# A change to a kernel

A Trainium2 kernel in raw Bass. Each change is traced through the code before it is run; then its result is given, and at the end why.

## The inputs

From the reference program:

~~~python
kernel_name = 'mk_cond_seq_d2_seqx_r2_1871d7'
~~~

The reference program's inputs, by name, type and shape:

~~~text
x: float32 [8, 512, 576]
cond_1152: float32 [8, 576]
L0_cond_W_qkv: float32 [576, 1728]
L0_cond_b_qkv: float32 [1728]
L0_cond_W_proj: float32 [576, 576]
L0_cond_b_proj: float32 [576]
L0_cond_W_fc1: float32 [576, 2304]
L0_cond_b_fc1: float32 [2304]
L0_cond_W_fc2: float32 [2304, 576]
L0_cond_b_fc2: float32 [576]
L0_cond_W_ada: float32 [576, 3456]
L0_cond_b_ada: float32 [3456]
L1_cond_P: float32 [576, 64]
L1_cond_W: float32 [2016, 576]
L1_cond_b: float32 [2016]
~~~

## The kernel

This version passes the check below. Parts that the changes do not touch are left out, as marked.

~~~python
import concourse.bass as bass
import numpy as np
from concourse import mybir
from contextlib import ExitStack
BATCH, TOKENS, C = 8, 512, 576
HEADS = 16
HD = C // HEADS
FF = 4 * C
RANK = 64
PAR = 128
KT = 4
REM = C - KT * PAR
HALF = C // 2
# ... lines 14 to 31 left out
def pieces(t):
    out = []
    col = t * PAR
    while col < (t + 1) * PAR:
        block, row = divmod(col, HD)
# ... lines 37 to 69 left out
    if unit[0] in ("tr", "p"):
# ... lines 71 to 105 left out
def build(nc, x, cond_t, w_ada, b_ada, w_qk, b_qk, w_v, b_v, w_proj, b_proj, w_fc1, b_fc1, w_fc2,
# ... lines 107 to 109 left out
    every = ExitStack()
    def sem(name):
        return every.enter_context(nc.semaphore(name))
    def sb(ctx, name, shape, dt=fp32):
        return ctx.enter_context(nc.sbuf_tensor(name, shape, dt))
    def f32(ap):
        return ap.bitcast(fp32)
    def alone(engine):
        engine.nop(nofuse=True)
    with every:
        PB = [every.enter_context(nc.psum_tensor(f"bank{i}", [PAR, 512], fp32)) for i in range(8)]
        ident = sb(every, "ident", [PAR, PAR])
# ... lines 122 to 168 left out
        STAGES = [(src, dst, n, t) for src, dst, n in SPLITS for t in range(KT + 1)]
# ... lines 170 to 173 left out
        def statistics(dve, b, tt):
            if tt == 0:
                dve.wait_ge(x_in, 16 * (b + 1))
            for half in range(2):
                dve.bn_stats(stats[:, tt, half, :], xln[:, tt, half * HALF:(half + 1) * HALF]).then_inc(st_done, 1)
# ... lines 179 to 187 left out
        def normalise(dve, b, tt):
            dve.wait_ge(rstd_step, 2 * b + 2)
            dve.tensor_scalar(xln[:, tt, :], xln[:, tt, :], mv[:, tt, 0:1], rstd[:, 1, tt:tt + 1],
                              ALU.subtract, ALU.mult).then_inc(ln_norm, 1)
        with nc.Block() as block:
# ... lines 193 to 211 left out
            def _(pool):
                load_x(pool, 0)
                pool.memset(ident[:, :], 0.0).then_inc(const_ready, 1)
# ... lines 215 to 224 left out
                for i, (src, dst, n, t) in enumerate(STAGES):
# ... lines 226 to 230 left out
                    pool.dma_start(stage[i % 3][0:rows, 0:n], src[t * PAR:t * PAR + rows, :]).then_inc(stage_in[i % 3], 16)
# ... lines 232 to 234 left out
            def _(act):
                act.wait_ge(cond_in, 16)
                act.activation(siluT[:, :, :], cond[:, :, :], ACT.Silu).then_inc(silu_done, 1)
                for i, (src, dst, n, t) in enumerate(STAGES):
                    rows = PAR if t < KT else REM
                    act.wait_ge(stage_in[i % 3], 16 * (i // 3 + 1))
                    act.activation(dst[0:rows, t if t < KT else 2 * KT, :], stage[i % 3][0:rows, 0:n], ACT.Copy).then_inc(hi_done, 1)
                act.wait_ge(hi_done, len(STAGES))
                act.activation(wlast[0:REM, :], f32(wp[0:REM, 2 * KT, :]), ACT.Copy).then_inc(wlast_done, 1)
            @block.vector
            def _(dve):
# ... lines 246 to 250 left out
                for t in range(KT + 1):
                    dve.tensor_scalar(bvb[:, t, :], bvb[:, t, :], bv[:, t:t + 1], None, ALU.mult).then_inc(bvb_done, 1)
                dve.wait_ge(g_mm, 1)
                dve.wait_ge(const_ready, 6)
                dve.tensor_copy(chol[:, 0:RANK], PB[5][0:RANK, 0:RANK]).then_inc(chol_init, 1)
                dve.tensor_copy(chol[:, RANK:2 * RANK], ident[0:RANK, 0:RANK]).then_inc(chol_init, 1)
# ... lines 257 to 259 left out
                def split_lo(i):
                    src, dst, n, t = STAGES[i]
                    dve.wait_ge(hi_done, i + 1)
                    if t < KT:
                        dve.tensor_tensor(dst[:, KT + t, :], stage[i % 3][:, 0:n], f32(dst[:, t, :]), ALU.subtract).then_inc(lo_done, 1)
                    else:
                        dve.tensor_tensor(dst[REM:PAR, 2 * KT, :], stage[i % 3][0:REM, 0:n], f32(dst[0:REM, 2 * KT, :]), ALU.subtract).then_inc(lo_done, 1)
                dve.wait_ge(bada_in, 16)
                for i, (c0, n) in enumerate(ADA_CHUNKS):
                    dve.wait_ge(ada_mm, i + 1)
                    dve.tensor_tensor(ada[:, c0:c0 + n], PB[i % 2][0:BATCH, 0:n], bada[:, c0:c0 + n], ALU.add).then_inc(ada_rows, 1)
# ... lines 271 to 284 left out
                for half in range(2):
                    dve.tensor_tensor(beff[:, half * HALF:(half + 1) * HALF], PB[2 + half][:, 0:HALF],
                                      bproj[:, half * HALF:(half + 1) * HALF], ALU.add).then_inc(beff_done, 1)
# ... lines 288 to 292 left out
                dve.tensor_tensor(wlast[96:97, :], beff[96:97, :], f32(bhi[96:97, :]), ALU.subtract).then_inc(beff_done, 1)
# ... lines 294 to 354 left out
        G, M, S, O = PB[0:2], PB[2:4], PB[4:6], PB[6]
# ... lines 356 to 390 left out
        with nc.Block() as block:
# ... lines 392 to 412 left out
            def _(pool):
# ... lines 414 to 419 left out
                def mask_row(k, base, matrix):
                    pool.wait_ge(elim, base + 1)
                    alone(pool)
                    pool.tensor_copy(onehot[:, :], ident[0:RANK, bass.ds(k, 1)]).then_inc(elim, 1)
# ... lines 424 to 427 left out
                    pool.tensor_scalar(masked[:, 0:matrix.shape[1]], matrix[:, :], onehot[:, :], None, ALU.mult).then_inc(row_masked, 1)
                def cholesky_mask(k):
                    mask_row(k, k * CHOLESKY_OPS, chol)
                def cholesky_step(k, b, h):
# ... lines 432 to 438 left out
                    pool.tensor_scalar(factor[:, :], column[:, :], inv[:, :], neg[:, :], ALU.mult, ALU.mult).then_inc(elim, 1)
                    pool.wait_ge(elim, base + 4)
                    alone(pool)
                    pool.tensor_scalar(masked[:, :], prow[:, :], factor[:, :], None, ALU.mult).then_inc(elim, 1)
                    pool.wait_ge(elim, base + 5)
                    pool.tensor_tensor(chol[:, :], chol[:, :], masked[:, :], ALU.add).then_inc(elim, 1)
                def turn_to_signs():
# ... lines 446 to 450 left out
                    pool.tensor_scalar(lu[:, :], chol[:, 2 * RANK:3 * RANK], invroot[:, :], None, ALU.mult).then_inc(elim, 1)
# ... lines 452 to 454 left out
                def sign_step(k, b, h):
# ... lines 456 to 462 left out
                    pool.tensor_scalar(sign[:, :], pivot[:, :], 0.0, -2.0, ALU.is_ge, ALU.mult).then_inc(elim, 1)
# ... lines 464 to 467 left out
                    pool.tensor_tensor(inv[:, :], pivot[:, :], sign[:, :], ALU.subtract).then_inc(elim, 1)
                    pool.wait_ge(elim, base + 5)
                    pool.tensor_tensor(inv[:, :], inv[:, :], minus1[:, :], ALU.pow).then_inc(elim, 1)
                    pool.tensor_tensor(placed[:, :], onehot[:, :], sign[:, :], ALU.mult).then_inc(elim, 1)
                    pool.wait_ge(elim, base + 7)
                    pool.tensor_tensor(scol[:, :], scol[:, :], placed[:, :], ALU.add).then_inc(elim, 1)
                    pool.tensor_scalar(factor[:, :], column[:, :], inv[:, :], neg[:, :], ALU.mult, ALU.mult).then_inc(elim, 1)
                    pool.wait_ge(elim, base + 9)
                    alone(pool)
                    pool.tensor_scalar(rows, prow[:, 0:RANK], factor[:, :], None, ALU.mult).then_inc(elim, 1)
# ... lines 478 to 492 left out
                def divide(b, n):
# ... lines 494 to 503 left out
                    pool.tensor_tensor(head, oraw[h % 2][:, :, :], recip[h % 2][:, :].unsqueeze(2).to_broadcast([PAR, TT, HD]), ALU.mult).then_inc(o_norm, 1)
# ... lines 505 to 543 left out
            def _(act):
                act.sem_inc(ot_done, 1)
                act.sem_inc(mrow_done, 1)
                def hT_his(it, f):
                    act.wait_ge(modulated, (it + 1) * (KT + 1) + f + 1)
                    bank = G[g_bank(it, ("ln", f))]
                    if f < KT:
                        act.activation(hT[:, f, :], bank[:, :], ACT.Copy).then_inc(hT_hi, 1)
                    else:
                        act.activation(hT[0:REM, 2 * KT, :], bank[0:REM, :], ACT.Copy).then_inc(hT_hi, 1)
                        act.activation(hT[REM:PAR, 2 * KT, :], bank[0:REM, :], ACT.Copy).then_inc(hT_hi, 1)
                def v_his(it, half, tt):
                    u = ("v", half, tt)
                    act.wait_ge(g_full, g_use(it, u) + 1)
                    act.activation(vv[:, tt, 8 * half:8 * half + 8, 0:HD], G[g_bank(it, u)][:, 0:HALF].rearrange("p (h d) -> p h d", d=HD), ACT.Copy).then_inc(v_hi, 1)
                def qk_his(it, t):
# ... lines 560 to 566 left out
                    act.activation(qkhi[t % 2][:, :], G[g_bank(it, u)][:, :], ACT.Identity, bias=bqk[:, t:t + 1]).then_inc(qk_hi, 1)
                def a_his(it, qt):
# ... lines 569 to 571 left out
                    act.activation(aT[:, 0:KT, :], XA, ACT.Copy).then_inc(a_hi, 1)
                    act.wait_ge(g_full, g_use(it, u) + 1)
                    act.activation(aT[0:REM, 2 * KT, :], G[g][0:REM, 0:PAR], ACT.Copy).then_inc(a_hi, 1)
                    act.activation(aT[REM:PAR, 2 * KT, :], G[g][0:REM, 0:PAR], ACT.Copy).then_inc(a_hi, 1)
# ... lines 576 to 583 left out
                def take_o(b, n):
# ... lines 585 to 587 left out
                    act.activation(ots[(n // TT - 1) % 2][:, :], O[0:2 * HD + 1, :], ACT.Copy).then_inc(ot_done, 1)
                def copy_mrow(b, h):
# ... lines 590 to 592 left out
                    act.activation(mrow[h % 2][:, :], XM, ACT.Copy).then_inc(mrow_done, 1)
# ... lines 594 to 596 left out
                def move_early(b):
# ... lines 598 to 600 left out
                    act.activation(oo[:, :, 0:EARLY * HD], early[:, :, :], ACT.Copy).then_inc(early_moved, 1)
# ... lines 602 to 624 left out
            def _(dve):
# ... lines 626 to 635 left out
                def modulate(it, f):
                    rows = PAR if f < KT else REM
                    bank = G[g_bank(it, ("ln", f))][0:rows, :]
                    dve.wait_ge(g_full, g_use(it, ("ln", f)) + 1)
                    dve.tensor_scalar(bank, bank, adaT[0:rows, 1, f, bass.ds(it + 1, 1)], adaT[0:rows, 0, f, bass.ds(it + 1, 1)],
                                      ALU.mult, ALU.add).then_inc(modulated, 1)
                def hT_los(it, f):
# ... lines 643 to 646 left out
                    dve.tensor_tensor(part, G[g_bank(it, ("ln", f))][0:rows, :], f32(hi), ALU.subtract).then_inc(g_free, 1)
                def v_los(it, half, tt):
# ... lines 649 to 651 left out
                    dve.tensor_tensor(heads[:, :, HD + 1:2 * HD + 1], G[g_bank(it, u)][:, 0:HALF].rearrange("p (h d) -> p h d", d=HD),
                                      f32(heads[:, :, 0:HD]), ALU.subtract).then_inc(g_free, 1)
                def qk_los(it, t):
                    u = ("qk", t)
                    dve.wait_ge(qk_hi, (it + shift(u)) * QK_TILES + t + 1)
                    dve.scalar_tensor_tensor(qklo[t % 2][:, :], G[g_bank(it, u)][:, :], bqk[:, t:t + 1], f32(qkhi[t % 2][:, :]),
                                             ALU.add, ALU.subtract).then_inc(g_free, 1)
                def a_los(it, qt):
                    g = g_bank(it, ("tr", qt))
                    dve.wait_ge(a_hi, 3 * ((it - 1) * TT + qt) + 1)
                    dve.tensor_tensor(aT[:, KT:2 * KT, :], XA, f32(aT[:, 0:KT, :]), ALU.subtract).then_inc(ax_free, 1)
                    dve.wait_ge(a_hi, 3 * ((it - 1) * TT + qt) + 3)
                    dve.tensor_tensor(aT[0:REM, A_PARTS - 1, :], G[g][0:REM, 0:PAR], f32(aT[0:REM, 2 * KT, :]),
                                      ALU.subtract).then_inc(g_free, 1)
                def gated(it, qt, half):
# ... lines 667 to 670 left out
                    cols = slice(half * HALF, (half + 1) * HALF)
                    dve.wait_ge(g_full, g_use(it, u) + 1)
                    dve.tensor_tensor(xo[qt % 2][:, cols], G[g_bank(it, u)][:, 0:HALF], gate[:, cols], ALU.mult).then_inc(g_free, 1)
                def take_row(it, h):
                    u = ("el", h)
                    dve.wait_ge(g_full, g_use(it, u) + 1)
                    dve.tensor_copy(prow[:, :], G[g_bank(it, u)][0:RANK, 0:3 * RANK]).then_inc(g_free, 1)
# ... lines 678 to 682 left out
                def p_los(b, n):
# ... lines 684 to 687 left out
                    dve.tensor_tensor(plo[n % 2][:, :], pf[n % 2][:, :], f32(phi[n % 2][:, :]), ALU.subtract).then_inc(p_lo, 1)
# ... lines 689 to 727 left out
            def _(pe):
# ... lines 729 to 744 left out
                def v_tile(it, half, tt, part):
# ... lines 746 to 748 left out
                    for (w, a, rows), first, last in halves(part, FULL_PASSES):
                        mm = pe.matmul(G[g_bank(it, u)][:, 0:HALF], hT[0:rows, a, tt * PAR:(tt + 1) * PAR],
                                       wv[0:rows, w, half * HALF:(half + 1) * HALF], start=first, stop=last)
                    if part == 1:
                        mm.then_inc(g_full, 1)
                def qk_tile(it, t, part):
# ... lines 755 to 759 left out
                    for (w, a, rows), first, last in halves(part, FULL_PASSES):
                        mm = pe.matmul(G[g_bank(it, u)][:, :], wqk[0:rows, w, t * PAR:(t + 1) * PAR], hT[0:rows, a, :],
# ... lines 762 to 764 left out
                def transpose_out(it, qt):
# ... lines 766 to 773 left out
                    for f in range(KT):
                        mm = pe.transpose(XA[:, f, :], oo[:, qt, f * PAR:(f + 1) * PAR], ident[:, :])
# ... lines 776 to 778 left out
                    pe.transpose(G[g][0:REM, 0:PAR], oo[:, qt, KT * PAR:C], ident[:, :]).then_inc(g_full, 1)
                def project(it, qt, half, part):
                    u = ("p", qt, half)
                    cols = slice(half * HALF, (half + 1) * HALF)
                    bank = G[g_bank(it, u)][:, 0:HALF]
# ... lines 784 to 788 left out
                    for (w, a, rows), first, last in halves(part, FULL_PASSES):
                        weights = wlast[:, cols] if last else wp[0:rows, w, cols]
                        mm = pe.matmul(bank, aT[0:rows, a, :], weights, start=first, stop=last)
                    if part == 1:
                        mm.then_inc(g_full, 1)
                def broadcast_row(it, h):
# ... lines 795 to 798 left out
                    pe.matmul(G[g_bank(it, u)][:, 0:3 * RANK], ones128[:, :], masked_row[:, :], start=True, stop=True).then_inc(g_full, 1)
# ... lines 800 to 810 left out
                def transpose_max(b, h):
# ... lines 812 to 815 left out
                    pe.transpose(XM, negm[h % 2][:, :], ident[:, :]).then_inc(mT, 1)
# ... lines 817 to 834 left out
                def transpose_o(b, n):
# ... lines 836 to 842 left out
                    for qt in range(TT):
                        mm = pe.transpose(X[:, qt * OW:qt * OW + 2 * HD + 1], ots[i][:, qt * PAR:(qt + 1) * PAR],
                                          ident[0:2 * HD + 1, 0:2 * HD + 1])
# ... lines 846 to 870 left out
                    if is_there(b, n):
                        values(b, n)
                run(pe, slot)
        acts.close()
        attn.close()
        FT = FF // PAR
# ... lines 877 to 888 stand in the diff
        rstd2 = sb(every, "rstd2", [PAR, 2])
        xa_in, fixed2 = sem("xa_in"), sem("fixed2")
        st2, mv2_done, rstd2_step, ln2 = (sem(n) for n in ("st2", "mv2_done", "rstd2_step", "ln2"))
        x1c = x1_d.rearrange("b (t p) c -> b p t c", p=PAR)
        def chunk_statistics(dve, n, tt):
            i = n * CT + tt
            dve.wait_ge(xa_in, 16 * (i + 1))
            for half in range(2):
                dve.bn_stats(stats2[:, half, :], xa[:, half * HALF:(half + 1) * HALF]).then_inc(st2, 1)
# ... lines 898 to 900 left out
        def chunk_normalise(dve, n, tt):
            dve.wait_ge(rstd2_step, 2 * (n * CT + tt) + 2)
            dve.tensor_scalar(xa[:, :], xa[:, :], mv2[:, 0:1], rstd2[:, 1:2], ALU.subtract, ALU.mult).then_inc(ln2, 1)
        def chunk_invert(pool, n, tt):
            i = n * CT + tt
# ... lines 906 to 910 left out
        rot = ExitStack()
        VC = 256
        NV = RANK * RANK // VC
        VR = 4
        vrow = [sb(rot, f"vrow{i}", [BATCH, VC]) for i in range(VR)]
        NS = 3
        FIRST_CHUNKS = 10
        wst = [sb(rot, f"wst{i}", [PAR, C]) for i in range(NS)]
        SQ = [RANK, BATCH, RANK]
        scratch = sb(rot, "scratch", [PAR, 9 * BATCH * RANK])
        skew, nskew, y1, y2, y3, ev, od, R, RT = (
            scratch[0:RANK, i * BATCH * RANK:(i + 1) * BATCH * RANK].rearrange("p (b j) -> p b j", j=RANK) for i in range(9))
        NR = 9 * BATCH * RANK // ((KT + 1) * VC)
        wr = [scratch[:, i * (KT + 1) * VC:(i + 1) * (KT + 1) * VC].rearrange("p (k n) -> p k n", n=VC) for i in range(NR)]
        over = sb(rot, "over", [RANK, SQUARINGS, BATCH])
        take = sb(rot, "take", [RANK, BATCH])
        half_of = sb(rot, "half_of", [RANK, SQUARINGS, BATCH])
        sq_sum = sb(rot, "sq_sum", [RANK, BATCH])
        frob = sb(rot, "frob", [RANK, BATCH])
        ones64 = sb(rot, "ones64", [RANK, RANK])
        upper = sb(rot, "upper", [RANK, RANK])
# ... lines 932 to 938 stand in the diff
        skew_in, prows_in = sem("skew_in"), sem("prows_in")
        rmm, rstep, sq_mm, sq_done = sem("rmm"), sem("rstep"), sem("sq_mm"), sem("sq_done")
        linv_mm, linv_done, ut_mm, ut_done = sem("linv_mm"), sem("linv_done"), sem("ut_mm"), sem("ut_done")
        e_mm, e_done, e_out = sem("e_mm"), sem("e_done"), [sem("e_out0"), sem("e_out1")]
        wst_in, whi, wlo = [sem(f"wst_in{i}") for i in range(NS)], sem("whi"), sem("wlo")
        b1_in, rmm_in, over_set, take_set = sem("b1_in"), sem("rmm_in"), sem("over_set"), sem("take_set")
        WS = []
        for q in range(FF // C):
            cols = slice(q * C, (q + 1) * C)
            for t in range(KT + 1):
                if t < KT:
                    WS.append((w_fc1[t * PAR:(t + 1) * PAR, cols], w1[:, t, cols], w1[:, KT + t, cols], PAR))
                else:
                    WS.append((w_fc1[KT * PAR:C, cols], w1[0:REM, 2 * KT, cols], w1[REM:PAR, 2 * KT, cols], REM))
# ... lines 953 to 955 left out
        def flat(m):
            return m[:, :, :].rearrange("p b j -> p (b j)")
        with nc.Block() as block:
            @block.sync
            def _(sp):
                sp.dma_start(prows[:, :], p_rows).then_inc(prows_in, 16)
                sp.dma_start(xa[:, :], x1c[0, :, 0, :]).then_inc(xa_in, 16)
# ... lines 963 to 966 left out
                for v in range(NV):
                    cols = slice(v * VC, (v + 1) * VC)
                    if v >= NR:
                        sp.wait_ge(vmm, v - NR + 1)
                    sp.dma_start(wr[v % NR][:, 0:KT, :], w_rot[0:KT * PAR, cols].rearrange("(k p) n -> p k n", p=PAR)).then_inc(wr_in[v % NR], 16)
                    sp.dma_start(wr[v % NR][0:REM + 1, KT, :], w_rot[KT * PAR:C + 1, cols]).then_inc(wr_in[v % NR], 16)
# ... lines 973 to 979 left out
                for f in range(KT + 1):
                    rows = PAR if f < KT else REM
                    sp.wait_ge(e_done, f + 1)
                    sp.dma_start(e_d[:, 0:rows, f * RANK:(f + 1) * RANK].rearrange("b p e -> p b e"), esb[f % 2][0:rows, :, :]).then_inc(e_out[f % 2], 16)
                for p in range(2):
                    sp.wait_ge(e_out[p], 16 * (3 - p))
                sp.wait_ge(b1_in, 16)
            @block.gpsimd
            def _(pool):
                def load(n):
# ... lines 990 to 997 stand in the diff
                    load(n)
                for n, (src, hi, lo, rows) in enumerate(WS):
                    pool.wait_ge(whi, n + 1)
                    if n:
                        pool.wait_ge(wlo, n)
                    pool.tensor_tensor(lo, wst[n % NS][0:rows, :], f32(hi), ALU.subtract).then_inc(wlo, 1)
# ... lines 1004 to 1007 left out
            def _(act):
                for n, (src, hi, lo, rows) in enumerate(WS):
                    act.wait_ge(wst_in[n % NS], 16 * (n // NS + 1))
                    act.activation(hi, wst[n % NS][0:rows, :], ACT.Copy).then_inc(whi, 1)
            @block.vector
            def _(dve):
# ... lines 1014 to 1017 left out
                    dve.wait_ge(rstep, done[0])
                step(dve.memset(ones64[:, :], 1.0))
                step(dve.tensor_scalar(upper[:, :], below[:, :], 2.0, 1.0, ALU.mult, ALU.add))
                step(dve.tensor_tensor(su[:, :], scol[:, :], invroot[:, :], ALU.mult))
                chunk_statistics(dve, 0, 0)
                chunk_normalise(dve, 0, 0)
                dve.wait_ge(linv_mm, 1)
# ... lines 1025 to 1031 stand in the diff
                        dve.wait_ge(vrow_out[v % VR], 16 * (v // VR))
                    dve.tensor_copy(vrow[v % VR][:, :], PB[v % 2][0:BATCH, 0:VC]).then_inc(vrow_done, 1)
                dve.wait_ge(skew_in, 16)
                step(dve.tensor_tensor(skew[:, :, :], skew[:, :, :], upper[:, :].unsqueeze(1).to_broadcast(SQ), ALU.mult))
                step(dve.tensor_tensor(y1[:, :, :], skew[:, :, :], skew[:, :, :], ALU.mult))
                dve.tensor_reduce(sq_sum[:, :], y1[:, :, :], AX.X, ALU.add).then_inc(rmm_in, 1)
                dve.wait_ge(rmm, 1)
                step(dve.tensor_copy(frob[:, :], PB[5][0:RANK, 0:BATCH]))
# ... lines 1040 to 1042 left out
                step(dve.tensor_scalar(half_of[:, :, :], over[:, :, :], -0.5, 1.0, ALU.mult, ALU.add))
                n = SQUARINGS
                while n > 1:
                    n //= 2
                    step(dve.tensor_tensor(half_of[:, 0:n, :], half_of[:, 0:n, :], half_of[:, n:2 * n, :], ALU.mult))
                step(dve.tensor_tensor(skew[:, :, :], skew[:, :, :], half_of[:, 0, :].unsqueeze(2).to_broadcast(SQ), ALU.mult))
                dve.tensor_scalar(nskew[:, :, :], skew[:, :, :], -1.0, None, ALU.mult).then_inc(rmm_in, 1)
                for n, y in enumerate((y1, y2, y3)):
                    dve.wait_ge(rmm, n + 2)
                    dve.tensor_copy(flat(y), PB[5][0:RANK, :]).then_inc(rmm_in, 1)
                eye = ident[0:RANK, 0:RANK].unsqueeze(1).to_broadcast(SQ)
                c = TAYLOR
                dve.wait_ge(rmm_in, 5)
                def series(out, c0, c1, c2, c3):
                    step(dve.tensor_scalar(flat(out), flat(y1), c1, None, ALU.mult))
                    step(dve.scalar_tensor_tensor(out=flat(out), in0=flat(y2), scalar=c2, in1=flat(out), op0=ALU.mult, op1=ALU.add))
                    if c3:
                        step(dve.scalar_tensor_tensor(out=flat(out), in0=flat(y3), scalar=c3, in1=flat(out), op0=ALU.mult, op1=ALU.add))
                    step(dve.tensor_scalar(flat(RT), flat(eye8), c0, None, ALU.mult))
                    step(dve.tensor_tensor(flat(out), flat(out), flat(RT), ALU.add))
# ... lines 1063 to 1065 left out
                dve.tensor_copy(flat(R), flat(ev)).then_inc(rmm_in, 1)
                dve.wait_ge(rmm, 6)
                series(ev, c[0], c[2], c[4], 0.0)
                step(dve.tensor_tensor(flat(ev), flat(ev), PB[6][0:RANK, :], ALU.add))
                step(dve.tensor_copy(flat(R), flat(od)))
                series(od, c[1], c[3], c[5], 0.0)
                dve.tensor_tensor(flat(od), flat(od), PB[7][0:RANK, :], ALU.add).then_inc(rmm_in, 1)
                dve.wait_ge(rmm, 7)
                dve.tensor_tensor(flat(R), flat(ev), PB[5][0:RANK, :], ALU.add).then_inc(sq_done, 1)
                dve.tensor_tensor(flat(RT), flat(ev), PB[5][0:RANK, :], ALU.subtract).then_inc(sq_done, 1)
                dve.sem_inc(sq_done, 2)
                with dve.Fori(0, SQUARINGS) as k:
# ... lines 1078 to 1080 left out
                    for g, batches in enumerate(GROUPS):
                        its = slice(batches[0], batches[-1] + 1)
# ... lines 1083 to 1085 left out
                        for m, bank in ((R, PB[2 * g]), (RT, PB[2 * g + 1])):
                            square = bank[0:RANK, 0:len(batches) * RANK].rearrange("p (b j) -> p b j", j=RANK)
                            dve.copy_predicated(m[:, its, :], took, square).then_inc(sq_done, 1)
                dve.wait_ge(sq_done, 4 * SQUARINGS + 4)
                dve.tensor_tensor(flat(R), flat(R), flat(eye8), ALU.subtract).then_inc(sq_done, 1)
                for f in range(KT + 1):
                    rows = PAR if f < KT else REM
                    dve.wait_ge(e_mm, f + 1)
# ... lines 1094 to 1099 stand in the diff
                pe.wait_ge(linv_done, 1)
                pe.wait_ge(prows_in, 16)
                for half in range(2):
                    mm = pe.matmul(PB[3 + half][0:RANK, 0:HALF], linvT[:, :], prows[:, half * HALF:(half + 1) * HALF], start=True, stop=True)
                mm.then_inc(ut_mm, 1)
                for v in range(NV):
# ... lines 1106 to 1108 left out
                    for t in range(KT + 1):
                        rows = PAR if t < KT else REM + 1
                        mm = pe.matmul(PB[v % 2][0:BATCH, 0:VC], siluT[0:rows, t, :], wr[v % NR][0:rows, t, :], start=(t == 0), stop=(t == KT))
                    mm.then_inc(vmm, 1)
                def products(bank, left, right, done, batches=range(BATCH)):
                    for b in batches:
                        at = b - batches[0]
                        mm = pe.matmul(bank[0:RANK, at * RANK:(at + 1) * RANK], left[:, b, :], right[:, b, :], start=True, stop=True)
# ... lines 1117 to 1119 left out
                pe.matmul(PB[5][0:RANK, 0:BATCH], ones64[:, :], sq_sum[:, :], start=True, stop=True).then_inc(rmm, 1)
                pe.wait_ge(rmm_in, 2)
                products(PB[5], nskew, skew, rmm)
                pe.wait_ge(rmm_in, 3)
                products(PB[5], y1, y1, rmm)
                pe.wait_ge(rmm_in, 4)
                products(PB[5], y1, y2, rmm)
                pe.wait_ge(rmm_in, 6)
                products(PB[6], y3, R, rmm)
                products(PB[7], y3, od, rmm)
                pe.wait_ge(rmm_in, 7)
                products(PB[5], nskew, od, rmm)
                pe.wait_ge(sq_done, 4)
                with pe.Fori(0, SQUARINGS) as k:
                    for g in range(2):
                        pe.wait_ge(sq_done, 4 * k + (2 * g + 2))
                        alone(pe)
                        products(PB[2 * g], RT, R, sq_mm, GROUPS[g])
                        products(PB[2 * g + 1], R, RT, sq_mm, GROUPS[g])
                pe.wait_ge(sq_done, 4 * SQUARINGS + 5)
                pe.wait_ge(ut_done, 2)
                for f in range(KT + 1):
# ... lines 1142 to 1158 stand in the diff
        yg = [x2T[:, :, :].rearrange("p f t -> p (f t)")[:, i * HALF:(i + 1) * HALF] for i in range(2)]
        Y, F, G = PB[0:4], PB[4:6], PB[6:8]
        EXTRAS = {1: ("t", 0), 2: ("z", 0), 3: ("o", 0), 4: ("t", 1), 5: ("z", 1), 6: ("o", 1), 9: ("ln", 0), 13: ("ln", 1)}
        STATS_AT, NORM_AT = {6: 0, 11: 1}, {7: 0, 12: 1}
        K_POS = {("t", 0): 0, ("z", 0): 2, ("o", 0): 3, ("t", 1): 5, ("z", 1): 7, ("o", 1): 8, ("ln", 0): 10, ("ln", 1): 12}
        K_ALL, K_TAIL = 14, 10
        def k_use(n, unit):
            if isinstance(n, int) and n < 0:
                return K_POS[unit] - K_TAIL
            if isinstance(n, int) and n == CHUNKS:
                return n * K_ALL + K_POS[unit] - K_TAIL
            return n * K_ALL + (K_POS[unit] + K_ALL - 2 * K_TAIL)
        def chunk_exists(n):
            return not isinstance(n, int) or 0 <= n < CHUNKS
# ... lines 1173 to 1184 stand in the diff
            for j in range(NC):
                chunk(0, j)
            with engine.Fori(1, BATCH - 1) as b:
                for j in range(NC):
                    chunk(b, j)
            for j in range(NC):
                chunk(BATCH - 1, j)
            chunk(BATCH, 0)
        with nc.Block() as block:
            @block.sync
            def _(sp):
                sp.wait_ge(padded, PADS)
                def load_xa(n, tt):
                    if tt == 1:
                        sp.wait_ge(k_full, k_use(n - 1, ("ln", 0)) + 2)
                    elif not isinstance(n, int) or n >= 1:
                        sp.wait_ge(k_full, k_use(n - 2, ("ln", 1)) + 2)
                    return xa[:, :].unsqueeze(1)
                def chunk(b, j):
                    n = b * NC + j
                    bn, first = (b, (j + 1) * CT) if j + 1 < NC else (b + 1, 0)
                    if chunk_exists(n + 1) and chunk_exists(n):
                        sp.dma_start(load_xa(n + 1, 0), x1c[bass.ds(bn, 1), :, first, :].rearrange("o p c -> p o c")).then_inc(xa_in, 16)
                    if j == 0 and chunk_exists(n):
                        if chunk_exists(n - 1):
                            sp.wait_ge(y_read, 2 * CT * n)
                            alone(sp)
                            sp.wait_ge(xs_biased, CT * n)
# ... lines 1213 to 1215 left out
                        if chunk_exists(n - 1):
                            sp.wait_ge(k_full, k_use(n, ("z", 1)) + 1)
# ... lines 1218 to 1220 left out
                    if chunk_exists(n - 1):
                        bp, jp = (b, j - 1) if j else (b - 1, NC - 1)
                        sp.wait_ge(out_done, 2 * CT * n)
                        sp.dma_start(outc[bass.ds(bp, 1), :, jp * CT:(jp + 1) * CT, :].rearrange("o p t c -> p o t c"), xs[:, :, :].unsqueeze(1)).then_inc(xs_out, 16)
                        sp.wait_ge(xs_out, 16 * n)
                        alone(sp)
                    if chunk_exists(n):
                        sp.dma_start(xs[:, :, :].unsqueeze(1), x1c[bass.ds(b, 1), :, j * CT:(j + 1) * CT, :].rearrange("o p t c -> p o t c")).then_inc(xs_in, 16)
# ... lines 1229 to 1232 left out
            def _(pool):
                def chunk(b, j):
                    n = b * NC + j
                    if chunk_exists(n - 1):
                        for k in range(2 * CT):
                            tt, cols = k // 2, slice(k % 2 * HALF, (k % 2 + 1) * HALF)
                            if k == 0:
                                pool.wait_ge(xs_biased, CT * n)
                            pool.wait_ge(y_read, 2 * CT * (n - 1) + k + 1)
                            pool.tensor_tensor(xs[:, tt, cols], xs[:, tt, cols], yg[k % 2], ALU.add).then_inc(x2_done, 1)
                    if j == 0 and chunk_exists(n):
                        pool.wait_ge(gate2_in, 32 * (b + 1))
                        pool.tensor_tensor(gb2[:, :], gate2[:, :], gb2[:, :], ALU.mult).then_inc(gb2_done, 1)
# ... lines 1246 to 1248 left out
                    if chunk_exists(n):
                        pool.wait_ge(xs_in, 16 * (n + 1))
                        for tt in range(CT):
                            pool.tensor_tensor(xs[:, tt, :], xs[:, tt, :], gb2[:, :], ALU.add).then_inc(xs_biased, 1)
# ... lines 1253 to 1256 left out
            def _(act):
                def chunk(b, j):
                    n = b * NC + j
                    for ft in range(FT):
                        m = n * FT + ft
                        if chunk_exists(n):
                            act.wait_ge(f_full, m + 1)
                            if not isinstance(m, int) or m >= 2:
                                act.wait_ge(fc2_mm, m - 1)
# ... lines 1266 to 1271 stand in the diff
                            main, rest = G[K_POS[unit] % 2], G[(K_POS[unit] + 1) % 2]
                            act.wait_ge(mod_done, i * (KT + 1) + KT)
                            act.activation(h[:, 0:KT, span], main[:, :].rearrange("p (f t) -> p f t", t=PAR), ACT.Copy).then_inc(h_hi, 1)
                            act.wait_ge(mod_done, i * (KT + 1) + KT + 1)
                            act.activation(h[0:REM, 2 * KT, span], rest[0:REM, 0:PAR], ACT.Copy).then_inc(h_hi, 1)
                            act.activation(h[REM:PAR, 2 * KT, span], rest[0:REM, 0:PAR], ACT.Copy).then_inc(h_hi, 1)
                run_chunks(act, chunk)
            @block.vector
            def _(dve):
                dve.sem_inc(k_free, 2)
                dve.memset(f32(h2T[0][REM:PAR, A_PARTS - 1, :]), 0.0).then_inc(padded, 1)
# ... lines 1283 to 1290 stand in the diff
                    dve.wait_ge(gelu_hi, m + 1)
                    if not isinstance(m, int) or m >= 2:
                        dve.wait_ge(fc2_mm, m - 1)
                    dve.tensor_tensor(glo[ft % 2][:, :], F[ft % 2][:, 0:CH], f32(ghi[ft % 2][:, :]), ALU.subtract).then_inc(g_lo, 1)
                def gated(bp, n):
                    dve.wait_ge(fc2_mm, (n + 1) * FT)
                    dve.wait_ge(gate2_in, 32 * (bp + 1))
                    for k in range(2 * CT):
                        m = n * 2 * CT + k
                        if not isinstance(m, int) or m >= 2:
                            dve.wait_ge(x2_done, m - 1)
                        dve.tensor_tensor(yg[k % 2], Y[k][:, 0:HALF], gate2[:, k % 2 * HALF:(k % 2 + 1) * HALF], ALU.mult).then_inc(y_read, 1)
                def modulate(it, bn, tt):
                    unit = ("ln", tt)
                    for f in range(KT + 1):
                        rows, bank = (PAR, G[K_POS[unit] % 2]) if f < KT else (REM, G[(K_POS[unit] + 1) % 2])
                        at = bank[0:rows, f % KT * PAR:(f % KT + 1) * PAR]
                        if f in (0, KT):
                            dve.wait_ge(k_full, k_use(it, unit) + f // KT + 1)
                        dve.tensor_scalar(at, at, adaT[0:rows, 3, f, bass.ds(bn, 1)], adaT[0:rows, 2, f, bass.ds(bn, 1)],
                                          ALU.mult, ALU.add).then_inc(mod_done, 1)
                def split_h(n, j, tt):
                    unit = ("ln", tt)
                    i, span, h = n * CT + tt, slice(tt * PAR, (tt + 1) * PAR), h2T[j % 2]
                    main, rest = G[K_POS[unit] % 2], G[(K_POS[unit] + 1) % 2]
                    dve.wait_ge(h_hi, 3 * i + 1)
                    dve.tensor_tensor(h[:, KT:2 * KT, span], main[:, :].rearrange("p (f t) -> p f t", t=PAR), f32(h[:, 0:KT, span]),
                                      ALU.subtract).then_inc(k_free, 1)
                    dve.wait_ge(h_hi, 3 * i + 3)
                    dve.tensor_tensor(h[0:REM, A_PARTS - 1, span], rest[0:REM, 0:PAR], f32(h[0:REM, 2 * KT, span]), ALU.subtract).then_inc(k_free, 1)
                def take(it, unit):
                    kind, tt = unit
                    pos, use = K_POS[unit], k_use(it, unit)
                    dve.wait_ge(k_full, use + 1)
                    if kind == "t":
                        if tt == 0:
                            dve.wait_ge(x2_done, 2 * CT * it)
                        dve.tensor_copy(x2T[:, 0:KT, :], G[pos % 2][:, :].rearrange("p (f t) -> p f t", t=PAR)).then_inc(k_free, 1)
# ... lines 1329 to 1335 stand in the diff
                            if half:
                                dve.wait_ge(k_full, use + 2)
                            dve.tensor_tensor(xs[:, tt, cols], xs[:, tt, cols], G[(pos + half) % 2][:, 0:HALF], ALU.add).then_inc(k_free, 1)
                        if tt == CT - 1:
                            dve.wait_ge(k_free, use + 4)
                            dve.sem_inc(out_done, 2 * CT)
                def chunk(b, j):
                    n = b * NC + j
                    bn = b if j + 1 < NC else b + 1
                    for ft in range(FT):
# ... lines 1346 to 1353 left out
                        unit = EXTRAS.get(ft - 1)
                        if unit and extra_exists(n, unit):
                            if unit[0] == "ln":
                                modulate(n, bn, unit[1])
                            else:
                                take(n, unit)
                        unit = EXTRAS.get(ft - 2)
                        if unit and unit[0] == "ln" and extra_exists(n, unit):
                            split_h(n + 1, j + 1, unit[1])
                run_chunks(dve, chunk)
            @block.tensor
            def _(pe):
                pe.wait_ge(padded, PADS)
# ... lines 1367 to 1373 left out
                def fc2(n, ft):
                    pe.wait_ge(g_lo, n * FT + ft + 1)
                    for tt in range(CT):
                        span = slice(tt * PAR, (tt + 1) * PAR)
                        for half in range(2):
                            if ft == 0 and chunk_exists(n - 1):
                                pe.wait_ge(y_read, 2 * CT * (n - 1) + 2 * tt + half + 1)
                            for i, (g, w) in enumerate(((ghi, 0), (ghi, 1), (glo, 0))):
                                mm = pe.matmul(Y[2 * tt + half][:, 0:HALF], g[ft % 2][:, span], w2[:, ft, w, half * HALF:(half + 1) * HALF],
                                               start=(ft == 0 and i == 0), stop=(ft == FT - 1 and i == 2))
                    mm.then_inc(fc2_mm, 1)
                def extra(b, j, unit):
                    kind, tt = unit
                    n = b * NC + j
                    pos, use = K_POS[unit], k_use(n, unit)
                    here, there = G[pos % 2], G[(pos + 1) % 2]
# ... lines 1390 to 1399 stand in the diff
                            mm = pe.transpose(here[:, f * PAR:(f + 1) * PAR], src[:, f * PAR:(f + 1) * PAR], ident[:, :])
# ... lines 1401 to 1407 stand in the diff
                        pe.wait_ge(e_in, 32 * (bp + 1))
                        alone(pe)
                        wide = ecur[:, :, :].rearrange("p f e -> p (f e)")
                        for f in range(KT + 1):
                            if f == KT:
                                pe.wait_ge(k_free, use + 2)
                                alone(pe)
                            mm = pe.matmul(here[:, 0:PAR], wide[:, f * RANK:f * RANK + PAR], x2T[:, f, :], start=(f == 0), stop=(f == KT))
                        mm.then_inc(k_full, 1)
                    else:
# ... lines 1418 to 1425 stand in the diff
                        if chunk_exists(n) and ft + 1 < FT:
                            fc1(n * FT + ft + 1, ft + 1, h2T[j % 2])
                        if ft + 1 == FT and chunk_exists(n + 1):
                            pe.wait_ge(k_free, k_use(n, ("ln", 1)) + 4)
                            fc1((n + 1) * FT, 0, h2T[(j + 1) % 2])
                        if ft in EXTRAS and extra_exists(n, EXTRAS[ft]):
# ... lines 1432 to 1484 left out
~~~

## The check

Each version is built for the chip and then run in the instruction-level simulator with its race detector on. The run must end, and the outputs must be finite and agree with the reference within bounds. A version can fail by a data race, a semaphore race, a deadlock, NaN or inf, wrong values, a read of memory that it has not written, or a refusal by the build. The simulator fills memory that was never written with NaN and refuses most reads of bytes that still belong to an earlier tile.

## Change 1, to the kernel above

~~~diff
--- before.py
+++ after.py
@@ -877,12 +877,11 @@
         w1 = sb(every, "w1", [PAR, W_PARTS, FF], fp32r)
         w2 = sb(every, "w2", [PAR, FT, 2, C], fp32r)
         b1 = sb(every, "b1", [PAR, FT])
-        UT = sb(every, "UT", [PAR, C])
+        U2 = sb(every, "U2", [PAR, C], fp32r)
         CH = 2 * PAR
         CT, NC = CH // PAR, TOKENS // CH
         CHUNKS = BATCH * NC
-        xa_wide = sb(every, "xa", [PAR, (KT + 1) * PAR])
-        xa = xa_wide[:, 0:C]
+        xa = sb(every, "xa", [PAR, C])
         stats2 = sb(every, "stats2", [PAR, 2, 6])
         mv2 = sb(every, "mv2", [PAR, 2])
         mhalf2 = sb(every, "mhalf2", [PAR, 1])
@@ -932,7 +931,8 @@
         linvT = sb(rot, "linvT", [RANK, RANK])
         su = sb(rot, "su", [RANK, 1])
         prows = sb(rot, "prows", [RANK, C])
-        esb = [sb(rot, f"esb{i}", [PAR, BATCH, RANK]) for i in range(2)]
+        UT = sb(rot, "UT", [RANK, C])
+        esb = [scratch[:, i * BATCH * RANK:(i + 1) * BATCH * RANK].rearrange("p (b j) -> p b j", j=RANK) for i in range(2)]
         eye8 = prows[:, 0:BATCH * RANK].rearrange("p (b j) -> p b j", j=RANK)
         wr_in = [sem(f"wr_in{i}") for i in range(NR)]
         vmm, vrow_done, vrow_out = sem("vmm"), sem("vrow_done"), [sem(f"vrow_out{i}") for i in range(VR)]
@@ -990,8 +990,7 @@
                     src, _, _, rows = WS[n]
                     pool.dma_start(wst[n % NS][0:rows, :], src).then_inc(wst_in[n % NS], 16)
                 pool.memset(mhalf2[:, :], -0.5).then_inc(fixed2, 1)
-                pool.memset(xa_wide[:, C:(KT + 1) * PAR], 0.0).then_inc(fixed2, 1)
-                pool.wait_ge(fixed2, 2)
+                pool.wait_ge(fixed2, 1)
                 chunk_invert(pool, 0, 0)
                 pool.wait_ge(vmm, FIRST_CHUNKS)
                 for n in range(NS):
@@ -1025,7 +1024,7 @@
                 dve.tensor_copy(linvT[:, :], PB[2][0:RANK, 0:RANK]).then_inc(linv_done, 1)
                 dve.wait_ge(ut_mm, 1)
                 for half in range(2):
-                    dve.tensor_scalar(UT[0:RANK, half * HALF:(half + 1) * HALF], PB[3 + half][0:RANK, 0:HALF], su[:, 0:1], None, ALU.mult).then_inc(ut_done, 1)
+                    dve.tensor_scalar(UT[:, half * HALF:(half + 1) * HALF], PB[3 + half][0:RANK, 0:HALF], su[:, 0:1], None, ALU.mult).then_inc(ut_done, 1)
                 for v in range(NV):
                     dve.wait_ge(vmm, v + 1)
                     if v >= VR:
@@ -1094,6 +1093,11 @@
                     if f >= 2:
                         dve.wait_ge(e_out[f % 2], 16 * (f // 2))
                     dve.tensor_copy(flat(esb[f % 2])[0:rows, :], PB[2 + f % 2][0:rows, :]).then_inc(e_done, 1)
+                rounded = prows[:, :].bitcast(fp32r)
+                dve.tensor_copy(rounded, UT[:, :]).then_inc(ut_done, 1)
+                dve.wait_ge(ut_done, 3)
+                dve.tensor_copy(U2[RANK:PAR, :], f32(rounded)).then_inc(ut_done, 1)
+                dve.tensor_tensor(U2[0:RANK, :], UT[:, :], f32(rounded), ALU.subtract).then_inc(ut_done, 1)
             @block.tensor
             def _(pe):
                 pe.transpose(PB[2][0:RANK, 0:RANK], chol[:, RANK:2 * RANK], ident[0:RANK, 0:RANK]).then_inc(linv_mm, 1)
@@ -1142,17 +1146,17 @@
                     rows = PAR if f < KT else REM
                     if f >= 2:
                         pe.wait_ge(e_done, f - 1)
-                    pe.matmul(PB[2 + f % 2][0:rows, :], UT[0:RANK, f * PAR:f * PAR + rows], flat(R), start=True, stop=True).then_inc(e_mm, 1)
+                    pe.matmul(PB[2 + f % 2][0:rows, :], UT[:, f * PAR:f * PAR + rows], flat(R), start=True, stop=True).then_inc(e_mm, 1)
         rot.close()
         mlp = ExitStack()
         every.enter_context(mlp)
-        xs_wide = sb(mlp, "xs", [PAR, CT, (KT + 1) * PAR])
-        xs = xs_wide[:, :, 0:C]
+        xs = sb(mlp, "xs", [PAR, CT, C])
         h2T = [sb(mlp, f"h2T{i}", [PAR, A_PARTS, CH], fp32r) for i in range(2)]
         ghi = [sb(mlp, f"ghi{i}", [PAR, CH], fp32r) for i in range(2)]
         glo = [sb(mlp, f"glo{i}", [PAR, CH], fp32r) for i in range(2)]
         x2T = sb(mlp, "x2T", [PAR, KT + 1, PAR])
-        dzT = sb(mlp, "dzT", [PAR, PAR])
+        dz_high = sb(mlp, "dz_high", [PAR, PAR], fp32r)
+        dz_low = sb(mlp, "dz_low", [PAR, PAR], fp32r)
         ecur = sb(mlp, "ecur", [PAR, KT + 2, RANK])
         gate2 = sb(mlp, "gate2", [PAR, C])
         gb2 = sb(mlp, "gb2", [PAR, C])
@@ -1173,12 +1177,12 @@
         def extra_exists(n, unit):
             return chunk_exists(n + 1) if unit[0] == "ln" else chunk_exists(n - 1)
         xs_in, xs_out = sem("xs_in"), sem("xs_out")
-        mod_done, h_hi = sem("mod_done"), sem("h_hi")
+        mod_done, h_hi, dz_hi = sem("mod_done"), sem("h_hi"), sem("dz_hi")
         k_full, k_free = sem("k_full"), sem("k_free")
         f_full, gelu_f, gelu_hi, g_lo, fc2_mm, y_read = (sem(n) for n in ("f_full", "gelu_f", "gelu_hi", "g_lo", "fc2_mm", "y_read"))
         gate2_in, e_in, gb2_done, xs_biased, x2_done, out_done = (sem(n) for n in ("gate2_in", "e_in", "gb2_done", "xs_biased", "x2_done", "out_done"))
         padded = sem("padded")
-        PADS = 6
+        PADS = 5
         outc = out.rearrange("b (t p) c -> b p t c", p=PAR)
         def run_chunks(engine, chunk):
             chunk(-1, NC - 1)
@@ -1266,6 +1270,10 @@
                             act.activation(ghi[ft % 2][:, :], F[ft % 2][:, 0:CH], ACT.Gelu_apprx_tanh, bias=b1[:, ft:ft + 1]).then_inc(gelu_hi, 1)
                             act.activation(F[ft % 2][:, 0:CH], F[ft % 2][:, 0:CH], ACT.Gelu_apprx_tanh, bias=b1[:, ft:ft + 1]).then_inc(gelu_f, 1)
                         unit = EXTRAS.get(ft - 1)
+                        if unit and unit[0] == "z" and extra_exists(n, unit):
+                            act.wait_ge(k_full, k_use(n, unit) + 1)
+                            for row in (0, RANK):
+                                act.activation(dz_high[row:row + RANK, :], G[K_POS[unit] % 2][0:RANK, 0:PAR], ACT.Copy).then_inc(dz_hi, 1)
                         if unit and unit[0] == "ln" and extra_exists(n, unit):
                             tt = unit[1]
                             i, span, h = (n + 1) * CT + tt, slice(tt * PAR, (tt + 1) * PAR), h2T[(j + 1) % 2]
@@ -1283,8 +1291,7 @@
                 dve.memset(f32(h2T[1][REM:PAR, A_PARTS - 1, :]), 0.0).then_inc(padded, 1)
                 dve.memset(x2T[REM:PAR, KT, :], 0.0).then_inc(padded, 1)
                 dve.memset(ecur[:, KT:KT + 2, :], 0.0).then_inc(padded, 1)
-                dve.memset(xs_wide[:, :, C:(KT + 1) * PAR], 0.0).then_inc(padded, 1)
-                dve.memset(UT[RANK:PAR, :], 0.0).then_inc(padded, 1)
+                dve.memset(f32(dz_low[0:RANK, :]), 0.0).then_inc(padded, 1)
                 dve.wait_ge(padded, PADS)
                 def gelu_lo(m, ft):
                     dve.wait_ge(gelu_f, m + 1)
@@ -1329,7 +1336,9 @@
                         dve.wait_ge(k_full, use + 2)
                         dve.tensor_copy(x2T[0:REM, KT, :], G[(pos + 1) % 2][0:REM, 0:PAR]).then_inc(k_free, 1)
                     elif kind == "z":
-                        dve.tensor_copy(dzT[:, :], G[pos % 2][:, 0:PAR]).then_inc(k_free, 1)
+                        dve.wait_ge(dz_hi, 2 * ((it - 1) * CT + tt) + 2)
+                        dve.tensor_tensor(dz_low[RANK:PAR, :], G[pos % 2][0:RANK, 0:PAR], f32(dz_high[0:RANK, :]),
+                                          ALU.subtract).then_inc(k_free, 1)
                     else:
                         for half in range(2):
                             cols = slice(half * HALF, (half + 1) * HALF)
@@ -1390,10 +1399,10 @@
                     if kind in ("ln", "t"):
                         if kind == "ln":
                             pe.wait_ge(ln2, (n + 1) * CT + tt + 1)
-                            src = xa_wide[:, :]
+                            src = xa[:, :]
                         else:
                             pe.wait_ge(x2_done, 2 * CT * (n - 1) + 2 * tt + 2)
-                            src = xs_wide[:, tt, :]
+                            src = xs[:, tt, :]
                         pe.wait_ge(k_free, use + 1)
                         alone(pe)
                         for f in range(KT):
@@ -1401,7 +1410,7 @@
                         mm.then_inc(k_full, 1)
                         pe.wait_ge(k_free, use + 2)
                         alone(pe)
-                        pe.transpose(there[:, 0:PAR], src[:, KT * PAR:(KT + 1) * PAR], ident[:, :]).then_inc(k_full, 1)
+                        pe.transpose(there[0:REM, 0:PAR], src[:, KT * PAR:C], ident[:, :]).then_inc(k_full, 1)
                     elif kind == "z":
                         bp = b if j else b - 1
                         pe.wait_ge(k_free, use + 1)
@@ -1418,8 +1427,9 @@
                         for half in range(2):
                             pe.wait_ge(k_free, use + 2)
                             alone(pe)
-                            pe.matmul((here, there)[half][:, 0:HALF], dzT[:, :], UT[:, half * HALF:(half + 1) * HALF],
-                                      start=True, stop=True).then_inc(k_full, 1)
+                            bank, cols = (here, there)[half][:, 0:HALF], slice(half * HALF, (half + 1) * HALF)
+                            pe.matmul(bank, dz_high[:, :], U2[:, cols], start=True, stop=False)
+                            pe.matmul(bank, dz_low[:, :], U2[:, cols], start=False, stop=True).then_inc(k_full, 1)
                 def chunk(b, j):
                     n = b * NC + j
                     for ft in range(FT):
~~~

### Trace

1. Hunks in order.
 - UT [128, 576] leaves `every`, and U2 [128, 576] fp32r joins it. `xa` loses its padding.
 - UT [64, 576] now sits in `rot`. `esb` becomes two views of `scratch` instead of own buffers.
 - The pool loses one memset, and its `fixed2` wait drops from 2 to 1.
 - The UT writes lose the `0:RANK` slice.
 - The vector queue gains three copies/subtracts through `rounded` (prows as fp32r), incrementing `ut_done`.
 - The e matmul reads `UT[:, ...]`.
 - `xs` loses padding; `dzT` becomes `dz_high` and `dz_low`.
 - `dz_hi` is added; PADS goes from 6 to 5.
 - The scalar engine gains two copies per z unit.
 - The vector z branch becomes a wait and a subtract.
 - The PE remainder transposes write 64 partitions, and the o matmul becomes two accumulating fp32r matmuls.

2. Space. In `every`, U2 replaces UT at 2304 bytes, and xa shrinks by 256. `rot` loses 4096 bytes and gains 2304. `mlp` gains 512 for the second dz buffer and loses 2*64*4 = 512 from xs. No phase grows.

3. Does `esb` overwrite live data? BATCH*RANK = 512, so esb[0] is scratch columns 0..511 (skew) and esb[1] is 512..1023 (nskew), now on 128 partitions. skew's last PE read is `products(PB[5], nskew, skew, rmm)`; nskew's last is `products(PB[5], nskew, od, rmm)`, which brings rmm to 7. The vector queue passes `dve.wait_ge(rmm, 7)` before the squarings, long before the first esb copy. The later reads are ev, R and RT, slots 5, 7 and 8.
 The wr views cover 3*1280 columns on 128 partitions. The vector engine waits `vmm` through v = NV-1, and PE reads each wr only after its load, so those writes are behind too.

4. esb out. f=0 writes slot 0, f=1 slot 1, f=2 waits e_out[0] >= 16, f=4 waits e_out[0] >= 32. The final `sp.wait_ge(e_out[p], 16 * (3 - p))` covers three DMAs on parity 0 and two on parity 1, before `rot.close()`. `flat(...)` takes a view as it already does for R.

5. `rounded` lies over prows and therefore over eye8. Who still reads eye8? Its last printed reader is `dve.tensor_tensor(flat(R), flat(R), flat(eye8), ALU.subtract).then_inc(sq_done, 1)`. PE waits `sq_done, 4 * SQUARINGS + 5` before the e matmuls, and the vector engine waits `e_mm, f + 1` up to 5. Hence that read has completed before the copy. PE's own prows reads ended with `ut_mm`, which the vector queue awaited.

6. ut_done values. Two UT writes give 2, the rounding copy gives 3, and the last two give 5. PE waits 2 before the e matmuls, so the vector engine's wait on e_mm also orders its own UT writes before its UT reads. `dve.wait_ge(ut_done, 3)` can be met only by the copy itself, since every increment is on this one queue in order. That wait matters because the Trainium skill, on the vector engine page, says the pipeline drain does not make a same-engine read after write safe. The two U2 writers cover disjoint partitions and read nothing of each other.

7. Operands of those lines. `U2[RANK:PAR, :]` is written from partition 0 to partition 64, 64 rows, legal starts. `U2[0:RANK, :]` has SBUF inputs UT and rounded both at partition 0, so the differing-quadrant hazard does not arise. Reading the upper U2 half instead of rounded would have raised it. U2 is written entirely, as fp32r, before the Block ends, and PE reads it only in the next Block.

8. Padding removal. The transposes now read `src[:, KT * PAR:C]`, 64 columns, so the unpadded xa and xs suffice, and produce `there[0:REM, 0:PAR]`. The readers are `G[(pos + 1) % 2][0:REM, 0:PAR]` in take, `rest[0:REM, 0:PAR]`, and modulate with rows = REM. No one reads partitions 64..127 of that tile. The memset of `x2T[REM:PAR, KT, :]` stays.
 Memsets counted: h2T[0], h2T[1], x2T, ecur, dz_low, which is 5 = PADS. `fixed2` keeps one printed increment with the wait at 1; lines of chunk_invert are left out.

9. The algebra of o. U2 rows 0..63 hold U low, rows 64..127 hold U high. dz_high has the rounded dz in both halves: hi*Ulow + hi*Uhigh. dz_low has zeros in rows 0..63 and the remainder below: low*Uhigh. Only low*low is missing, which is negligible. The first matmul has start=True, stop=False, and the second start=False, over the same bank and 128 partitions, with nothing between on PE, so it accumulates. `here` rows 64..127 of z (a neighbouring piece of ecur) are no longer read.

10. Counts for z at n=1. The scalar engine sees EXTRAS.get(2) at ft=3, waits k_full >= use+1, and copies G[0] twice: dz_hi 2. Vector waits 2*((1-1)*2+0)+2 = 2. For tt=1 it is 4; at n=2, tt=0, 2*2+2 = 6. At the last n=16, tt=1: 2*(15*2+1)+2 = 64, and 16 chunks by two tiles by two give 64. The scalar test sits outside `if chunk_exists(n)`, so the last chunk(BATCH, 0) runs it as well. Banks: pos 2 gives G[0], pos 7 gives G[1], on PE, scalar and vector alike.

11. Can scalar and vector, or PE, meet in a G bank? Vector's subtract follows both scalar copies through dz_hi, and k_free comes only from vector's subtract. PE's o waits k_free use+2, that is every earlier use freed, so dz_low and, through vector, dz_high are complete.

12. Are dz buffers overwritten while PE still reads? Within a chunk the k_full units before z1 are t0 2, z0 1, o0 2, t1 2; z1's own makes position 7 + 1. Both writers wait k_full at that value. o0's increments are on its second matmul of each half, and the TensorE page states that matmuls complete in program order, so the first ones are done too. Across chunks the ln units lie between, and the same count holds.

13. Deadlock. Does the scalar engine, stopped at ft=3 for z0, hold up PE? It has already issued both gelus of ft=3. PE issues z at ft=2 after fc1 of 3; z needs t0's copies, which vector does at ft=2 after gelu_lo(2). None of that needs scalar work beyond ft=2 in the printed lines. o0 at PE ft=3 needs vector's ft=3 take, which needs scalar's ft=3 copies, already reachable. z1 at ft=5 repeats this. The e load for a new batch waits on z1's k_full, and z with j = 0 uses b - 1, so there is no ring. fc2's place in the ft loop is left out.

14. New operand rules. Scalar writes partitions 64..127 from PSUM 0..63 into SBUF, a start at a quadrant boundary. Vector's subtract has one PSUM input and one SBUF input, within the one-PSUM-input limit. The zeroing of dz_low is an fp32 view of partitions 0..63, never overwritten; rows 64..127 are written before each read.

15. Weighing. No fault was found. The riskiest access is `rounded` over eye8, closed by `dve.wait_ge(e_mm, f + 1)` behind PE's `sq_done, 4 * SQUARINGS + 5`; next is dz_high reuse, closed by `act.wait_ge(k_full, k_use(n, unit) + 1)`. Remaining doubt lies in left-out lines and in fp32r rounding by the vector copy. The forecast is a pass.

Verdict before the run: it passes the check (chance of passing: 87 in 100).

### Result

The version passed the check. It also gave the right result on a Trainium2 chip.

## Why change 1 passed

A near version was refused by the build:

~~~text
AssertionError: ran out of SBUF while allocating tensor esb1 (dt.float32[128, 8, 64]); need 2048B, have 1120B (base=228224, top=229344)
  line 1495, in kernel: declare(nc, laid)
  line 1489, in declare: build(nc, **aps)
  line 936, in build: esb = [sb(rot, f"esb{i}", [PAR, BATCH, RANK]) for i in range(2)]
  line 114, in sb: return ctx.enter_context(nc.sbuf_tensor(name, shape, dt))
~~~

From that version to this one (the hunks that bear on the fault; 9 others are left out):

~~~diff
--- before.py
+++ after.py
@@ -882,6 +882,5 @@
         CT, NC = CH // PAR, TOKENS // CH
         CHUNKS = BATCH * NC
-        xa_wide = sb(every, "xa", [PAR, (KT + 1) * PAR])
-        xa = xa_wide[:, 0:C]
+        xa = sb(every, "xa", [PAR, C])
         stats2 = sb(every, "stats2", [PAR, 2, 6])
         mv2 = sb(every, "mv2", [PAR, 2])
@@ -932,7 +931,7 @@
         linvT = sb(rot, "linvT", [RANK, RANK])
         su = sb(rot, "su", [RANK, 1])
+        prows = sb(rot, "prows", [RANK, C])
         UT = sb(rot, "UT", [RANK, C])
-        prows = sb(rot, "prows", [RANK, C])
-        esb = [sb(rot, f"esb{i}", [PAR, BATCH, RANK]) for i in range(2)]
+        esb = [scratch[:, i * BATCH * RANK:(i + 1) * BATCH * RANK].rearrange("p (b j) -> p b j", j=RANK) for i in range(2)]
         eye8 = prows[:, 0:BATCH * RANK].rearrange("p (b j) -> p b j", j=RANK)
         wr_in = [sem(f"wr_in{i}") for i in range(NR)]
~~~

The place where the near version ran out is the space in `rot`. The case is decided by a builder rule that the message shows: each tensor allocated with `nc.sbuf_tensor` needs its own free bytes per partition.

The near version gave `esb` two buffers of its own while `UT` [64, 576] (2304 bytes) stood in `rot` in addition to the `U2` of the same size in `every`. `esb1` needed 2048 bytes and 1120 were left, so it was 928 short. The decisive line is `esb = [scratch[:, i * BATCH * RANK:...` , which takes no new bytes and saves 4096. The narrower `xa` saves another 256, which alone would not cover 928. The order of `prows` and `UT` does not change the sum.

Sharing is sound by the code. The two views lie over `skew` and `nskew`, and within `wr[0]`, whose matmuls the vector queue has awaited through `vmm`. The last matmul set to read either is `products(PB[5], nskew, od, rmm)`, and the vector queue passes `dve.wait_ge(rmm, 7)` before the squarings and the first `esb` copy. The matmuls that feed those copies read `UT` and `R`, and `R` is the eighth slice of `scratch`, clear of both views. Reuse of a view waits on `e_out[f % 2]`.

In the earlier passing kernel separate `esb` buffers fitted because the only `UT` stood in `every`, with no `U2`.

The trace in hindsight. The forecast was right. Step 2 decided the space: `rot` goes down 4096 and up 2304, net 1792 less, and `xa` gives 256 more, so the phase shrinks by 2048. Step 3 closed the price of that saving, the overlap with `skew` and `nskew`. Step 15 ranked `rounded` over `eye8` as riskiest, whereas the near run broke on space, which step 2 had already closed. Step 13 rests partly on left-out lines: the place of `gelu_lo` and `fc2` in the `ft` loop. Step 8 leaves part of `chunk_invert` open. The pass settles for the check, and the right result on the chip for that run, the doubts about fp32r rounding by the vector copy and about the left-out lines.

To carry over. When a change adds a buffer to a nearly full scope and makes others into views of scratch, add up the bytes per scope, then find the last reader of each overlaid slice and the wait that puts it before the first new write.
